# A change to a kernel

A Trainium2 kernel in raw Bass. Each change is traced through the code before it is run; then its result is given, and at the end why.

## The inputs

From the reference program:

~~~python
kernel_name = 'mk_seq_preln_d1_jaxref_r8_c625b3'
~~~

The reference program's inputs, by name, type and shape:

~~~text
L0_attn_x: float32 [4, 1024, 256]
L0_attn_Wqa: float32 [256, 64]
L0_attn_Wqb: float32 [64, 3072]
L0_attn_Wkva: float32 [256, 128]
L0_attn_Wkvb: float32 [64, 4096]
L0_attn_Wout: float32 [2048, 256]
L0_ffn_gate_w: float32 [64, 256]
L0_ffn_mask_up_w: float32 [8, 256, 8]
L0_ffn_gate_proj_w: float32 [8, 176, 256]
L0_ffn_up_proj_w: float32 [8, 176, 256]
L0_ffn_down_proj_w: float32 [8, 256, 176]
L0_ffn_inv_map: int32 [8, 8]
~~~

## The kernel

This version passes the check below. Parts that the changes do not touch are left out, as marked.

~~~python
import numpy as np
import concourse.bass as bass
from concourse import mybir
from contextlib import ExitStack
F32 = mybir.dt.float32
F32R = mybir.dt.float32r
BF16 = mybir.dt.bfloat16
I32 = mybir.dt.int32
ALU = mybir.AluOpType
ACT = mybir.ActivationFunctionType
AX = mybir.AxisListType
B, N, D = 4, 1024, 256
H, NOPE, VD, ROPE = 16, 128, 128, 64
QH = NOPE + ROPE
RANK = 64
P = 128
KC = D // P
NT = N // P
PAIRS = H // 2
# ... lines 20 to 23 left out
GI = G * I
MC = GI // P
GU = 2 * I
GB = 2 * P
QC = 512
NC2 = N // QC
PW = [[(4 * c + j + 1) * P for j in range(4)] for c in range(NC2)]
# ... lines 31 to 34 left out
PARTS = [4, 8]
RING = 5
OB = 4
WQ = 2 * P
def mm(nc, out, lhsT, rhs, start, stop):
    return nc.tensor.matmul(out, lhsT, rhs, start=start, stop=stop, skip_group_check=True)
# ... lines 41 to 49 left out
def attention_prepare(nc, t, ins, block):
    with ExitStack() as ctx:
        def sb(name, shape, dt=F32):
            return ctx.enter_context(nc.sbuf_tensor(name, shape, dt))
        def sem(name):
            return t.sem(name)
# ... lines 56 to 61 left out
        xTh, xTl = sb("xTh", [P, 2, KC, N], F32R), sb("xTl", [P, 2, KC, N], F32R)
        u_rot1, u_rot2 = sb("u_rot1", [P, 2, QC]), sb("u_rot2", [64, 2, QC])
        wqt = sb("wq_turned", [P, 2, 2, ROPE], F32R)
        stats, aggr = sb("stats", [P, B, NT, 6]), sb("aggr", [P, 2, NT, 2])
# ... lines 66 to 145 left out
        HEADS = list(range(4, H)) + [0, 1, 2, 3]
# ... lines 147 to 170 left out
        COUNT = {}
# ... lines 172 to 178 left out
        def before(b, n=1):
# ... lines 180 to 203 left out
        t.last_of = {x[0]: done(x) for order in (TENSOR, VECTOR, SCALAR, POOL) for x in order}
# ... lines 205 to 281 left out
        def _(pe):
# ... lines 283 to 324 left out
            def products(x):
                i = x[1]
                w = heads[:, i, :]
                pe.wait_ge(heads_loaded[i // 4], 32)
                mm(nc, ps[:, bank(x), 0:RANK], w[:, 0:P], w[:, P:P + RANK], True, True)
                return mm(nc, ps[:, bank(x), RANK:RANK + D], w[:, P + RANK:], wout[:, HEADS[i], :], True, True)
            job = {"xT_ps": transpose_x, "proj_ps": project, "values_ps": transpose_values, "prod_ps": products}
# ... lines 332 to 337 left out
        def _(act):
# ... lines 339 to 373 left out
            def products_high(x):
                i = x[1]
                h, at = HEADS[i], bank(PR(i))
# ... lines 377 to 398 left out
            job = {"turned_high": turned_high, "u_high": early_high, "in_high": in_high, "x_normal": normalize, "xT_high": input_high, "xq_high": query_input,
# ... lines 400 to 404 left out
        def _(dve):
# ... lines 406 to 408 left out
            def statistics(x):
                _, b, g = x
                dve.wait_ge(x_loaded[b % 2][g], 16 * (turn(b) // 2 + 1))
                for i in range(4):
                    nc.vector.bn_stats(stats[:, b, 4 * g + i, :], xb[b % 2][:, 4 * g + i, :]).then_inc(bn_done, 1)
# ... lines 414 to 422 left out
            def query_low(x):
                _, b, c = x
                cols = slice(c * QC, (c + 1) * QC)
# ... lines 426 to 445 left out
            def products_low(x):
                i = x[1]
                h, at = HEADS[i], bank(PR(i))
# ... lines 449 to 479 left out
            job = {"turned_low": turned_low, "u_rotated": early_rotated, "u_turned": early_turned,
# ... lines 481 to 483 left out
            for x in VECTOR:
                job[x[0]](x).then_inc(DONE[x[0]], 1)
        @block.gpsimd
        def _(pool):
            def scale(x):
                _, b, g = x
                n, at = COUNT[x], (slice(None), b % 2, slice(4 * g, 4 * g + 4))
                pool.wait_ge(*done(ST(b, g)))
                nc.gpsimd.tensor_scalar(vareps[at], aggr[at][:, :, 1], EPS, None, ALU.add).then_inc(epsilon, 1)
                nc.gpsimd.tensor_scalar(nmean[at], aggr[at][:, :, 0], -1.0, None, ALU.mult)
                pool.wait_ge(epsilon, n)
                nc.gpsimd.tensor_tensor(rstd[at], vareps[at], minus_half[:], ALU.pow).then_inc(root, 1)
# ... lines 496 to 502 left out
            def key_low(x):
                _, b, c = x
                cols = slice(c * QC, (c + 1) * QC)
# ... lines 506 to 513 left out
            job = {"u_added": early_sum, "u_low": lambda x: early_low(nc.gpsimd, x), "scale_ready": scale, "k_added": key_sum, "k_low": key_low}
            nc.gpsimd.memset(minus_half[:], -0.5)
            nc.gpsimd.memset(t.mask[:, 0:N - P], 0.0).then_inc(t.mask_cleared, 1)
            for x in POOL:
                job[x[0]](x).then_inc(DONE[x[0]], 1)
HT, HN = NT // 2, N // 2
WORDS = [5 * KC * GB, 6 * KC * GB]
PIECES = [[(a, min(a + (1024 if a < 2048 else 512), w)) for a in (0, 1024, 2048, 2560) if a < w] for w in WORDS]
FIRST_QUAD, SECOND_QUAD = (0, 2, 1), (1, 0, 2, 3)
# ... lines 523 to 531 left out
def router_state(t, ins, sb, sem):
# ... lines 533 to 538 left out
    t.stats, t.aggr, t.rstd = sb("f_stats", [P, HT, 6]), sb("f_aggr", [P, HT, 2]), sb("f_rstd", [P, HT])
# ... lines 540 to 548 left out
    t.xTh, t.xTl, t.sT = t.qh, t.ql, t.xq
# ... lines 550 to 554 left out
    t.xn_ready, t.xT_ps, t.xT_h, t.xT_l = sem("f_xn_ready"), sem("f_xT_ps"), sem("f_xT_h"), sem("f_xT_l")
    t.lg_ps, t.lg_sub, t.lg_exp, t.w_sel = sem("logits_ps"), sem("logits_shifted"), sem("logits_exp"), sem("w_selected")
    t.wT_ps, t.wT_sb = sem("wselT_ps"), sem("wselT_sb")
    t.fl_ps, t.fl_sub, t.fl_exp = sem("flat_ps"), sem("flat_shifted"), sem("flat_exp")
    t.soft_rdy, t.sT_ps, t.sT_rdy = sem("soft_ready"), sem("sT_ps"), sem("sT_ready")
    t.first_high, t.first_low = sem("first_quad_high"), sem("first_quad_low")
    t.mu_loaded, t.x2_stored = sem("mask_up_loaded"), sem("x2_stored")
    t.mw_ps, t.mw_h, t.mw_rdy = sem("mw_ps"), sem("mw_high"), sem("mw_ready")
    t.mw_zero, t.mw_l, t.mass_turned, t.mass_kept = sem("mw_zero"), sem("mw_low"), sem("mass_turned"), sem("mass_kept")
# ... lines 564 to 566 left out
def early_experts(nc, t):
    with ExitStack() as ctx:
        def sb(name, shape, dt=F32):
            return ctx.enter_context(nc.sbuf_tensor(name, shape, dt))
        t.wth, t.wtl = [], []
        t.x2.append(sb("x2_1", [P, HT, D]))
        t.mu4 = sb("mu4", [P, KC, G, 4 * GS])
        for q in range(2):
            t.wth.append(sb(f"wth_{q}", [P, WORDS[q]], F32R))
            t.wtl.append(sb(f"wtl_{q}", [P, WORDS[q]], F32R))
        t.x2.append(sb("x2_2", [P, HT, D]))
        t.mwh, t.mw = sb("mwh", [P, 2, MASK_WORDS], F32R), sb("mw", [P, 2, MASK_WORDS], F32R)
    t.raw[0].append(t.raw_third)
    t.raw[1].append(t.v32[:, 1].rearrange("p t c -> p (t c)"))
def half_cols(H):
    return slice(H % 2 * HN, (H % 2 + 1) * HN)
def load_experts(nc, t, ins, q, pieces):
    for (a, b), raw in list(zip(PIECES[q], t.raw[q]))[pieces]:
        nc.sync.dma_start(raw, ins["gate_up"][:, q * WORDS[0] + a:q * WORDS[0] + b]).then_inc(t.gu_loaded[q], 16)
# ... lines 586 to 591 stand in the diff
    return w[q][:, first:first + GB].rearrange("p (u c) -> p u c", u=2)[:, :, rows]
def mask_windows(q):
    pure = [(4 * q + gg, 6 * q + gg, 0, P, 0) for gg in range(4)]
    mixed = {}
    for m, at in [(10, GB)] + [(5, GB + 96)] if q else [(4, GB)]:
        for gg in range(4):
            mixed[m, gg] = (4 * q + gg, m, 0, 48, at)
        for g, rows, _ in MEMBERS[m]:
            mixed[m, g % 4] = (g, m, min(rows.start, P - 48), 48, at)
# ... lines 601 to 606 left out
        for g, m, first, width, at in mask_windows(q):
# ... lines 608 to 614 left out
def mask_low(nc, t, q, bank):
    nc.vector.wait_ge(t.mw_h, q + 1)
    nc.vector.scalar_tensor_tensor(out=t.mw[:, q, mask_words(q)], in0=bank[:, mask_words(q)], scalar=t.hl_sign[:, 1:2],
                                   in1=t.mwh[:, q, mask_words(q)].bitcast(F32), op0=ALU.mult, op1=ALU.add)        .then_inc(t.mw_l, 1)
# ... lines 619 to 621 left out
def mask_spread(nc, t, q):
    nc.gpsimd.wait_ge(t.mw_l, q + 1)
    nc.gpsimd.wait_ge(t.mw_zero, 2 * q + 2)
    copied = MASK_DONE[4] if q else 0
    for m in (5, 6, 7, 8, 9, 10) if q else range(5):
        for g, rows, _ in MEMBERS[m]:
            row = slice(32 * (g % 4), 32 * (g % 4) + 32)
            if m in MIXED:
                at = GB + 96 if m == 5 else GB
                first = rows.start - min(rows.start, P - 48)
# ... lines 632 to 642 left out
    to = t.mass_dram[H % 2].rearrange("g (t a i) -> a (g t) i", a=4, i=32)
    for a in range(4):
        nc.sync.dma_start(to[a], t.massT[32 * a:32 * a + 32, :]).then_inc(t.mass_kept, 16)
def first_quad_high(nc, t, n):
    (a, b), raw = PIECES[0][n], t.raw[0][n]
    nc.scalar.wait_ge(t.gu_loaded[0], 16 * len(PIECES[0]))
    nc.scalar.copy(t.wth[0][:, a:b], raw).then_inc(t.first_high, 1)
def first_quad_low(nc, t, n):
    (a, b), raw = PIECES[0][n], t.raw[0][n]
    nc.vector.wait_ge(t.first_high, FIRST_QUAD.index(n) + 1)
    nc.vector.tensor_tensor(t.wtl[0][:, a:b], raw, t.wth[0][:, a:b].bitcast(F32), ALU.subtract).then_inc(t.first_low, 1)
def load_router(nc, t, ins):
    nc.sync.dma_start(t.x2[0][:], t.x2_dram.rearrange("b (t p) d -> b p t d", p=P)[0][:, 0:HT, :])\
        .then_inc(t.x2_loaded[0], 16)
    nc.sync.dma_start(t.gw_raw[:], ins["gate_w"]).then_inc(t.r_loaded, 16)
    nc.sync.dma_start(t.hl_sign[:], ins["hl_sign"]).then_inc(t.r_loaded, 16)
    nc.sync.dma_start(t.eid[:], ins["eid"]).then_inc(t.r_loaded, 16)
    nc.sync.dma_start(t.inv_raw[:], ins["inv_map"].partition_broadcast(P)).then_inc(t.r_loaded, 16)
# ... lines 661 to 666 left out
def router_tensor(nc, t, H, part, bank):
    pe = nc.tensor
    if part in (0, 1):
        k, xn = part, t.xn_others if H else t.xn_first
        if k == 0:
            pe.wait_ge(t.xn_ready, HT * (H + 1))
            if H >= 1:
                pe.wait_ge(t.sT_rdy, 2 * H)
        elif H >= 1:
            pe.wait_ge(t.xT_l, 2 * H + 1)
        for i in range(HT):
            last = pe.transpose(bank[:, i * P:(i + 1) * P], xn[:, i, k * P:(k + 1) * P], t.ident[:])
        last.then_inc(t.xT_ps, 1)
    elif part == 2:
        pe.wait_ge(t.xT_l, 2 * H + 2)
        if H == 0:
            pe.wait_ge(t.gw_l, 1)
        for i in range(HT):
            tok = slice(H % 2 * HN + i * P, H % 2 * HN + (i + 1) * P)
            for k in range(KC):
                mm(nc, bank[:, 2 * i * E:2 * (i + 1) * E], t.xTh[:, k, tok],
                   t.gw[:, k].rearrange("p a e -> p (a e)"), k == 0, False)
                last = mm(nc, bank[:, 2 * i * E:(2 * i + 1) * E], t.xTl[:, k, tok], t.gw[:, k, 0], False, k == KC - 1)
        last.then_inc(t.lg_ps, 1)
    elif part == 3:
        pe.wait_ge(t.w_sel, H + 1)
        for i in range(HT // 2):
            last = pe.transpose(bank[:, i * P:(i + 1) * P], t.wsel[:, 2 * i:2 * i + 2, :].rearrange("p t e -> p (t e)"),
                                t.ident[:])
        last.then_inc(t.wT_ps, 1)
    elif part == 4:
        pe.wait_ge(t.wT_sb, H + 1)
        for i in range(HT):
            last = mm(nc, bank[:, i * E:(i + 1) * E], t.wselT[:, i // 2, :], t.onehot[:, i % 2, :], True, True)
        last.then_inc(t.fl_ps, 1)
    else:
        q = part - 5
        if q == 0:
            pe.wait_ge(t.soft_rdy, 4 * H + 4)
        else:
            pe.wait_ge(t.sT_rdy, 2 * H + 1)
        for i in range(HT):
            src = t.sst[:, i * G + 4 * q:i * G + 4 * q + 4, :].rearrange("p g s -> p (g s)")
            last = pe.transpose(bank[:, i * P:(i + 1) * P], src, t.ident[:])
        last.then_inc(t.sT_ps, 1)
def router_scalar(nc, t, H, part, bank):
    act = nc.scalar
    if part in (0, 1):
        act.wait_ge(t.xT_ps, 2 * H + part + 1)
        act.copy(t.xTh[:, part, half_cols(H)], bank).then_inc(t.xT_h, 1)
# ... lines 717 to 722 left out
    elif part == 4:
        act.wait_ge(t.fl_sub, H + 1)
# ... lines 725 to 728 left out
def router_vector(nc, t, H, part, bank):
# ... lines 730 to 738 left out
    if part == 0:
        dve.wait_ge(t.x2_loaded[H % 3], 16 * (H // 3 + 1))
        for i in range(HT):
            dve.bn_stats(t.stats[:, i, :], t.x2[H % 3][:, i, :]).then_inc(t.st1, 1)
# ... lines 743 to 745 left out
        for i in range(HT):
            dve.bn_aggr(t.aggr[:, i, :], t.stats[:, i, :]).then_inc(t.st2, 1)
    elif part in (1, 2):
        k = part - 1
        dve.wait_ge(t.xT_h, 2 * H + k + 1)
        dve.tensor_tensor(t.xTl[:, k, half_cols(H)], bank, t.xTh[:, k, half_cols(H)].bitcast(F32),
                          ALU.subtract).then_inc(t.xT_l, 1)
# ... lines 753 to 773 left out
    elif part == 6:
# ... lines 775 to 785 left out
        dve.tensor_tensor(lgf, lgf, t.r8[:].unsqueeze(2).to_broadcast([P, HT * G, GS]), ALU.subtract)\
            .then_inc(t.fl_sub, 1)
# ... lines 788 to 820 left out
    to = t.xn_others if H else t.xn_first
    nc.gpsimd.tensor_scalar(to[:, i, :], t.x2[H % 3][:, i, :], t.aggr[:, i, 0:1], t.rstd[:, i:i + 1], ALU.subtract,
                            ALU.mult).then_inc(t.xn_ready, 1)
def attention(nc, t, ins, block):
    with ExitStack() as ctx:
        def sb(name, shape, dt=F32):
            return ctx.enter_context(nc.sbuf_tensor(name, shape, dt))
        def sem(name):
            return t.sem(name)
        qh, ql, rot1, mask = t.qh, t.ql, t.rot1, t.mask
        pT = [sb("pT_first", [P, 2, BLOCKS[0], 4 * S32]), None]
        probs = sb("probs", [P, RING, N])
        pT[1] = sb("pT_second", [P, 2, BLOCKS[1], 4 * S32])
        acc = sb("acc", [P, 2, NT, D])
        o32 = sb("o32", [P, NC2, QC])
        oh, ol = sb("oh", [P, N], F32R), sb("ol", [P, N], F32R)
        rot2 = sb("rot2", [64, 2, QC])
        vrep = sb("vrep", [P, 2, N // S32, RANK])
        nmax, lsum, linv = sb("nmax", [P, 2, 2, 4]), sb("lsum", [P, 2, 2, 4]), sb("linv", [P, 2, 32])
        linv_t = sb("linv_t", [P, 2, 32])
        linv_b = sb("linv_b", [P, 2, QC])
        banks = ctx.enter_context(nc.psum_tensor("aps", [P, 8, 512], F32))
        sps = banks[:].rearrange("p b n -> p (b n)")
        wq_loaded = [sem("wq_even_loaded"), sem("wq_odd_loaded")]
        wq_kept = [sem("wq_0_kept"), sem("wq_1_kept")]
        keys_loaded = [sem("keys_even_loaded"), sem("keys_odd_loaded")]
        values_loaded = [sem("values_even_loaded"), sem("values_odd_loaded")]
        acc_loaded = [sem("x_even_loaded"), sem("x_odd_loaded")]
        x2_stored, mask_loaded, mask_cleared = t.x2_stored, t.mask_loaded, t.mask_cleared
# ... lines 850 to 857 left out
        pv_done = sem("pv_done")
        o_sb, o_high, o_low = sem("o_in_sbuf"), sem("o_high"), sem("o_low")
        y_ps, y_added = sem("y_ps"), sem("y_added")
# ... lines 861 to 866 left out
        def PV(c, part):
            return ("p", c, part)
        def Y(c, i):
            return ("y", c, i)
# ... lines 871 to 892 left out
        def O(c):
            return ("o", c)
        def OHIGH(c):
            return ("ohigh", c)
        def OLOW(c):
            return ("olow", c)
        def ACC(c, i):
            return ("acc", c, i)
# ... lines 901 to 940 left out
        AFTER_EXPERTS = [x for x in VECTOR if x[0] == "max" and x[1] == 1][2]
        def R(part):
            return ("router", part)
        LAST = B * PAIRS
# ... lines 945 to 958 stand in the diff
            if x[0] in ("q", "raw", "sw", "rot", "high", "low"):
                return 1 if x[1] == 0 else 0
            if x[0] in ("s", "max", "exp", "tr"):
                return 0
            if x[0] in ("y", "acc"):
# ... lines 964 to 978 left out
        def scalar_body(r):
            return body(SCALAR, SCALAR_FIRST, SCALAR_LAST, r)
        def pool_body(r):
            return [] if r < 0 else body(POOL, POOL_FIRST, POOL_LAST, r)
        def sync_body(r):
            return body(SYNC, SYNC_FIRST, SYNC_LAST, r)
        SS = [x for x in TENSOR if x[0] == "s"]
        COUNT, KINDS = {}, {}
# ... lines 987 to 993 stand in the diff
            return COUNT[x, r]
        def of(kind, x):
            return (kind,) + x[1:]
        def at_pair(x, pair):
            return count(x, pair - age(x))
        def last_of(kind, c, pair):
            return max(at_pair(x, pair) for x in TENSOR + VECTOR + SCALAR if x[0] == kind and x[1] == c)
# ... lines 1001 to 1005 left out
        def rot_slot(x, r):
            return (count(of("raw", x), r) - 1) % 2
        def bank_of(x, r):
            return (BANK_LAST if r == LAST else BANK_FIRST if r == 0 else BANK)[x]
        def banks_of(x, r):
            if x[0] == "p":
# ... lines 1012 to 1018 stand in the diff
            users = set()
            for bank in banks_of(x, r):
                n = USERS[bank].index((x, r))
# ... lines 1022 to 1027 left out
        def rotate(eng, x, r):
            _, c, a = x
            n, k = count(x, r), rot_slot(x, r)
            cols = slice(c * QC, (c + 1) * QC)
            eng.wait_ge(q_swapped[k], 32 * ((count(of("raw", x), r) + 1) // 2))
            eng.tensor_tensor(rot2[:, k, :], rot2[:, k, :], t.sinT[:, cols], ALU.mult).then_inc(q_turned, 1)
            eng.tensor_tensor(rot1[0:64, k, :], rot1[0:64, k, :], t.cosT[0:64, cols], ALU.mult).then_inc(q_turned, 1)
            eng.wait_ge(q_turned, 2 * n)
            eng.tensor_tensor(rot1[0:64, k, :], rot1[0:64, k, :], rot2[:, k, :], ALU.add).then_inc(q_add, 1)
        def query_low(eng, x, r):
            _, c, a = x
            cols = slice(c * QC, (c + 1) * QC)
            eng.wait_ge(q_high, count(HIGH(c, a), r))
# ... lines 1041 to 1046 left out
        def _(sp):
            def keep_inverses(x, r):
                c, pair = x[1], r + age(x)
                if pair > 0:
                    sp.wait_ge(o_sb, at_pair(O(c), pair - 1))
                sp.wait_ge(l_turned, count(INV(c), r))
# ... lines 1053 to 1060 left out
            def swap(x, r):
                k = rot_slot(x, r)
                sp.wait_ge(q_raw, count(of("raw", x), r))
                sp.dma_start(rot2[0:32, k, :], rot1[32:64, k, :]).then_inc(q_swapped[k], 16)
                sp.dma_start(rot2[32:64, k, :], rot1[0:32, k, :]).then_inc(q_swapped[k], 16)
            def load_wq(pair):
                sp.dma_start(t.wqs[:, pair % 2].bitcast(F32), t.wq_dram[pair % PAIRS]).then_inc(wq_loaded[pair % 2], 16)
            def queries_of_second_half(pair):
                sp.wait_ge(q_ps, max(at_pair(Q(1, a), pair) for a in range(2)))
            def scores_of(pair):
                sp.wait_ge(s_ready, max(last_of("s", c, pair) for c in range(NC2)))
            def load_keys(b, n, half):
                keys, cols = (t.kTh, t.kTl, t.xq)[n], slice(half * QC, (half + 1) * QC)
# ... lines 1074 to 1078 left out
            def load_acc(b, n):
                tiles = slice(2 * n, 2 * n + 2)
                sp.dma_start(acc[:, 1 - b % 2, tiles, :], x_v[b][:, tiles, :]).then_inc(acc_loaded[b % 2], 16)
            def store_acc(b, n):
                tiles = slice(2 * n, 2 * n + 2)
                sp.dma_start(x2_v[b][:, tiles, :], acc[:, 1 - b % 2, tiles, :]).then_inc(x2_stored, 16)
            def all_added(pair):
                for c in range(NC2):
                    sp.wait_ge(y_added, last_of("acc", c, pair))
            def after_job(r, n):
                b, k = divmod(r, PAIRS)
                if r == 0:
                    if n == 1:
# ... lines 1092 to 1094 left out
                        for k in range(2):
                            sp.dma_start(t.wq_dram[k], t.wqs[:, k].bitcast(F32)).then_inc(wq_kept[k], 16)
# ... lines 1097 to 1112 left out
                if b in (1, 2) and n == 5 and 3 <= k <= 6:
                    sp.wait_ge(x2_stored, 64 * b)
                    load_acc(b + 1, k - 3)
                if r == LAST - PAIRS:
                    if n == 1:
                        sp.wait_ge(x2_stored, 64)
# ... lines 1119 to 1123 left out
            job = {"spw": keep_inverses, "spr": spread_inverses, "sw": swap}
            for kind in ("proj_ps", "u_low", "x_normal", "scale_ready", "prod_low", "rope_low"):
                sp.wait_ge(*t.last_of[kind])
            for r in BODIES:
                if 1 <= r and r + 1 < LAST:
# ... lines 1129 to 1131 left out
                    if r == 1:
                        sp.wait_ge(t.wq_stored, 16 * (PAIRS - 2))
# ... lines 1134 to 1140 left out
                if r in (PAIRS + 1, 2 * PAIRS + 1):
                    sp.wait_ge(pv_done, last_of("p", 1, r - 2))
# ... lines 1143 to 1145 left out
                if r == LAST - 1:
                    queries_of_second_half(LAST - 2)
                    load_experts(nc, t, ins, 0, slice(2, 3))
                    sp.wait_ge(pv_done, last_of("p", 0, LAST - 1))
                    sp.dma_start(t.x2[1][:], x2_v[0][:, HT:2 * HT, :]).then_inc(t.x2_loaded[1], 16)
                    sp.dma_start(t.mu4[:], ins["mask_up_w"]).then_inc(t.mu_loaded, 16)
            scores_of(LAST - 1)
            queries_of_second_half(LAST - 1)
            load_experts(nc, t, ins, 1, slice(0, 4))
# ... lines 1155 to 1163 stand in the diff
                def banks_free(x):
                    for bank in banks_of(x, r):
                        if USERS[bank][0] == (x, r):
                            for reader in t.bank_free[bank]:
                                pe.wait_ge(*reader)
                    for y, rr in bank_users(x, r):
                        if y[0] == "s":
                            pe.wait_ge(e_done, count(of("exp", y), rr))
                        elif y[0] == "q":
                            pe.wait_ge(q_raw, count(of("raw", y), rr))
                        elif y[0] == "p":
                            pe.wait_ge(o_sb, count(O(y[1]), rr))
                        elif y[0] == "y":
                            pe.wait_ge(y_added, count(of("acc", y), rr))
# ... lines 1178 to 1184 left out
                def q_job(x):
# ... lines 1186 to 1190 left out
                    else:
                        pe.wait_ge(*t.last_of["prod_low"])
# ... lines 1193 to 1197 left out
                def s_job(x):
# ... lines 1199 to 1203 left out
                    else:
                        pe.wait_ge(q_split, at_pair(LOW(c, a), r))
                    banks_free(x)
                    w, off = PW[c][j], place(c, j)
                    at = at_of(x, r)
                    tok = slice((4 * c + j) * P, (4 * c + j + 1) * P)
# ... lines 1210 to 1217 left out
                def pv_job(x):
                    _, c, part = x
                    pair = r + age(x)
                    if part == 0:
# ... lines 1222 to 1224 left out
                        pe.wait_ge(p_turned, last_of("tr", c, pair))
# ... lines 1226 to 1238 left out
                    last.then_inc(pv_done, 1)
                def y_job(x):
                    _, c, i = x
                    pair = r + age(x)
                    pe.wait_ge(o_low, at_pair(OLOW(c), pair))
                    banks_free(x)
                    for k in range(2):
                        tok = slice((4 * c + 2 * i + k) * P, (4 * c + 2 * i + k + 1) * P)
                        out = banks[:, bank_of(x, r), k * D:(k + 1) * D]
                        for n, (o, w) in enumerate(((oh, t.w2h), (oh, t.w2l), (ol, t.w2h))):
                            last = mm(nc, out, o[:, tok], w[:, pair % PAIRS, :], n == 0, n == 2)
                    last.then_inc(y_ps, 1)
                def router_job(x):
                    part = x[1]
                    if part in (0, 1):
                        banks_free(x)
# ... lines 1255 to 1263 stand in the diff
                run(r)
        @block.scalar
        def _(act):
            def run(r):
                def raw_job(x):
                    _, c, a = x
                    act.wait_ge(q_ps, count(Q(c, a), r))
                    n = count(x, r)
                    if n > 2:
                        y, rr = next(z for z in RAWS if count(*z) == n - 2)
                        act.wait_ge(q_split, count(of("low", y), rr))
                    nc.scalar.copy(rot1[:, rot_slot(x, r), :], banks[:, bank_of(Q(c, a), r), :]).then_inc(q_raw, 1)
                def high_job(x):
                    _, c, a = x
                    pair = r + age(x)
                    act.wait_ge(q_add, count(ROT(c, a), r))
                    if pair > 0:
                        act.wait_ge(s_ready, max(at_pair(y, pair - 1) for y in SS if y[1:3] == (c, a)))
                    nc.scalar.copy(qh[:, a, c * QC:(c + 1) * QC], rot1[:, rot_slot(x, r), :]).then_inc(q_high, 1)
                def exp_job(x):
                    _, c, a, j = x
                    w, at = PW[c][j], at_of(S(c, a, j), r)
                    if r > 0:
                        act.wait_ge(l_inv, at_pair(INV(c), r - 1))
                    before = slot_before(x, r)
                    if before:
                        act.wait_ge(p_turned, count(of("tr", before[0]), before[1]))
                    act.wait_ge(m_ready, count(MAX(c, a, j), r))
# ... lines 1292 to 1294 left out
                def ohigh_job(x):
                    _, c = x
                    pair = r + age(x)
                    act.wait_ge(o_sb, count(O(c), r))
                    if pair > 0:
                        act.wait_ge(y_ps, max(at_pair(Y(c, i), pair - 1) for i in range(2)))
                    nc.scalar.copy(oh[:, c * QC:(c + 1) * QC], o32[:, c, :]).then_inc(o_high, 1)
                def router_job(x):
                    router_scalar(nc, t, 0, x[1], router_bank(x[1]))
                def mask_job(x):
                    mask_high(nc, t, 0, banks[:, BANK_LAST[MASK], :])
                def quad_job(x):
                    act.wait_ge(p_turned, last_of("tr", 1, LAST - 1))
                    act.wait_ge(pv_done, last_of("p", 0, LAST - 1))
                    first_quad_high(nc, t, x[1])
                job = {"raw": raw_job, "high": high_job, "exp": exp_job, "ohigh": ohigh_job, "router": router_job,
# ... lines 1311 to 1317 left out
            act.wait_ge(*t.last_of["prod_ps"])
# ... lines 1319 to 1322 left out
        def _(dve):
            def run(r):
                def max_job(x):
                    _, c, a, j = x
                    at = at_of(S(c, a, j), r)
# ... lines 1328 to 1330 left out
                    dve.wait_ge(s_ready, count(S(c, a, j), r))
# ... lines 1332 to 1335 left out
                def turn_job(x):
                    _, c, a, j = x
                    w = PW[c][j]
                    dve.wait_ge(e_done, count(EXP(c, a, j), r))
                    if r > 0:
                        dve.wait_ge(pv_done, last_of("p", c, r - 1))
                    if r == 0 and c == 1:
                        dve.wait_ge(t.wq_stored, 16 * (PAIRS - 2))
                        for kind in ("proj_ps", "rope_high", "turned_high", "in_high", "k_low", "k_high"):
                            dve.wait_ge(*t.last_of[kind])
# ... lines 1346 to 1348 left out
                def inv_job(x):
                    _, c = x
                    pair = r + age(x)
                    dve.wait_ge(e_done, last_of("exp", c, pair))
# ... lines 1353 to 1356 left out
                    dve.wait_ge(l_inv, count(x, r))
                    nc.vector.transpose(linv_t[:, c, :], linv[:, c, :]).then_inc(l_turned, 1)
                def o_job(x):
                    _, c = x
                    pair = r + age(x)
                    dve.wait_ge(pv_done, last_of("p", c, pair))
                    dve.wait_ge(l_sb[c], 32 * (pair + 1))
                    if pair > 0:
                        dve.wait_ge(o_low, at_pair(OLOW(c), pair - 1))
                    nc.vector.tensor_tensor(by_token(o32[:, c, :]),
                                            banks[:, OB:OB + 4, 0:4 * S32].rearrange("p a (j i) -> p a j i", j=4),
                                            by_token(linv_b[:, c, :]), ALU.mult).then_inc(o_sb, 1)
                def acc_job(x):
# ... lines 1370 to 1375 left out
                    dve.wait_ge(y_ps, count(Y(c, i), r))
                    nc.vector.tensor_tensor(to, banks[:, bank_of(Y(c, i), r), :], to, ALU.add).then_inc(y_added, 1)
# ... lines 1378 to 1382 left out
                def router_job(x):
                    part = x[1]
                    if part == 1:
                        dve.wait_ge(s_ready, max(last_of("s", c, LAST - 1) for c in range(NC2)))
                        dve.wait_ge(m_ready, max(last_of("max", c, LAST - 1) for c in range(NC2)))
# ... lines 1388 to 1391 left out
                def mask_job(x):
# ... lines 1393 to 1395 left out
                job = {"max": max_job, "tr": turn_job, "inv": inv_job, "o": o_job, "acc": acc_job,
# ... lines 1397 to 1408 left out
        def _(pool):
            def run(r):
# ... lines 1411 to 1414 left out
                def olow_job(x):
                    _, c = x
                    cols = slice(c * QC, (c + 1) * QC)
                    pool.wait_ge(o_high, count(OHIGH(c), r))
# ... lines 1419 to 1424 left out
                def zero_job(x):
                    pool.wait_ge(t.first_low, len(PIECES[0]))
                    mask_clear(nc, t, 0)
                job = {"rot": rot_job, "low": low_job, "olow": olow_job, "stats": stats_job, "zero": zero_job}
                for x in pool_body(r):
                    job[x[0]](x)
                    if r == LAST - 1 and x == [y for y in pool_body(r) if y[0:2] == ("low", 1)][-1]:
                        pool.wait_ge(q_ps, max(at_pair(Q(1, a), LAST - PAIRS - 1) for a in range(2)))
                        router_root(nc, t, 0)
                        for i in range(HT):
                            router_norm(nc, t, 0, i)
# ... lines 1436 to 1449 stand in the diff
        sb("filler", [P, EARLY_AT - 2 * SLOTS * HN - MC * D])
# ... lines 1451 to 1456 stand in the diff
        r_bank = banks[:, 7, :]
        def y_of(i):
            return banks[:, 4 + i // 2, i % 2 * D:(i % 2 + 1) * D]
        gu_h, gu_lv, gu_lp = sem("gate_up_high"), sem("gate_up_low_by_vector"), sem("gate_up_low_by_pool")
        d_h, d_l = sem("down_high"), sem("down_low")
        x_loaded, x_stored = t.x2_loaded, [sem(f"f_x_stored_{k}") for k in range(3)]
        mass_loaded = [sem(f"mass_{m}_loaded") for m in range(MC)]
# ... lines 1464 to 1470 stand in the diff
            return range(4 * q, min(4 * q + 4, MC))
        def tok(H):
            return slice(H % 2 * HN, (H % 2 + 1) * HN)
# ... lines 1474 to 1476 left out
        def router_parts(at, n):
            H, m = divmod(n, MC)
# ... lines 1479 to 1484 left out
        def _(sp):
            def half(v, H, tiles=slice(0, HT)):
                first = H % 2 * HT
# ... lines 1488 to 1490 left out
            def store(H, tiles=slice(0, HT)):
                sp.wait_ge(o_ready, HT * H + tiles.stop)
                sp.dma_start(half(out_v, H, tiles), x2[H % 3][:, tiles, :]).then_inc(x_stored[H % 3], 16)
            def spread_mass(H, m):
                if H > 0:
                    sp.wait_ge(weighted, (H - 1) * MC + m + 1)
                for g, rows, _ in MEMBERS[m]:
                    row = t.mass_dram[H % 2, g]
# ... lines 1499 to 1510 stand in the diff
                    if H + 2 < HALVES:
                        sp.wait_ge(x_stored[(H - 1) % 3], 16 * ((H - 1) // 3 + 1))
                        load(H + 2)
                keep_mass(nc, t, H + 1)
                sp.wait_ge(t.mass_kept, 64 * (H + 2))
                for m in range(MC):
# ... lines 1517 to 1523 left out
        @block.tensor
        def _(pe):
            def products(n, u):
                H, m = divmod(n, MC)
                if m == 0:
# ... lines 1529 to 1537 stand in the diff
                if u == 0 and m in (0, 5):
                    pe.wait_ge(t.sT_rdy, 2 * H + (1 if m == 0 else 2))
                if u == 0 and H == 0:
                    pe.wait_ge(t.mw_rdy, MASK_DONE[m])
                for q, e in entries:
                    last = mm(nc, banks[:, 2 * (n % 2) + u, :], t.mwz[q][e][:, u * P:(u + 1) * P], t.sT[:, q, tok(H)],
                              False, (q, e) == entries[-1])
                last.then_inc((gate_ps, up_ps)[u], 1)
            def down(n):
# ... lines 1547 to 1552 stand in the diff
                for i in range(HT):
                    for j, (a, w) in enumerate(((aTh, dh), (aTh, dl), (aTl, dh))):
                        last = mm(nc, y_of(i), a[:, n % SLOTS, i * P:(i + 1) * P], w[:, m, :], m == 0 and j == 0 and i % 2 == 0,
                                  m == MC - 1 and j == 2)
                last.then_inc(d_done, 1)
            def parts(n):
                for H, part in router_parts(PE_AT, n):
                    router_tensor(nc, t, H, part, r_bank)
            for n in range(TOTAL + LAG):
# ... lines 1562 to 1577 stand in the diff
                        soft(n, u)
                    parts(n)
                    if n == 2:
                        pe.wait_ge(gu_lv, 2)
                        pe.wait_ge(gu_lp, 2)
                        mask_products(nc, t, 1, banks[:, 6, :])
                if n >= LAG:
# ... lines 1585 to 1593 stand in the diff
                act.wait_ge(down_loaded, 16)
                m = thirds(q)
                nc.scalar.copy(dh[:, m.start:m.stop, :], raw_d[:, m.start:m.stop, :]).then_inc(d_h, 1)
            def silu(n):
# ... lines 1598 to 1600 left out
                nc.scalar.activation(sg[:, n % SLOTS, :], banks[:, 2 * (n % 2), :], ACT.Silu).then_inc(silu_done, 1)
            def high(n):
                act.wait_ge(act_done, n + 1)
                if n >= SLOTS:
                    act.wait_ge(d_done, n - SLOTS + 1)
                nc.scalar.copy(aTh[:, n % SLOTS, :], act_sb[:, n % SLOTS, :]).then_inc(aT_h, 1)
# ... lines 1607 to 1618 stand in the diff
                if n in (1, 2):
                    down_high(n)
                if n == 2:
                    mask_high(nc, t, 1, banks[:, 6, :])
                parts(n)
            high(TOTAL - 1)
        @block.vector
        def _(dve):
            def second_quad_low():
                for n in (0, 2):
                    (a, b), raw = PIECES[1][n], t.raw[1][n]
                    dve.wait_ge(gu_h, SECOND_QUAD.index(n) + 1)
# ... lines 1631 to 1650 left out
            def add_up(H):
                dve.wait_ge(d_done, (H + 1) * MC)
                for i in range(HT):
                    tile = x2[H % 3][:, i, :]
                    nc.vector.tensor_tensor(tile, y_of(i), tile, ALU.add).then_inc(o_ready, 1)
            def parts(n):
                for H, part in router_parts(DVE_AT, n):
                    router_vector(nc, t, H, part, r_bank)
# ... lines 1659 to 1665 stand in the diff
                if n == 0:
                    down_low(0)
                if n > 0:
                    low(n - 1)
                if n in (2, 3):
                    down_low(n - 1)
                if n == 2:
                    mask_low(nc, t, 1, banks[:, 6, :])
# ... lines 1674 to 1679 left out
        def _(pool):
            def second_quad_low():
                for n in (1, 3):
                    (a, b), raw = PIECES[1][n], t.raw[1][n]
                    pool.wait_ge(gu_h, SECOND_QUAD.index(n) + 1)
# ... lines 1685 to 1712 left out
def build(nc, ins, out):
    with ExitStack() as ctx:
# ... lines 1715 to 1722 left out
        def shared(name, shape, dt=F32):
            return ctx.enter_context(nc.sbuf_tensor(name, shape, dt))
        def sem(name):
            return ctx.enter_context(nc.semaphore(name))
        with nc.sbuf_tensor("raw_numbers", [P, 10 * N], F32) as raw:
            t.early_x = [raw[:, 2 * N * k:2 * N * (k + 1)] for k in range(2)]
            t.early_xn = raw[:, 8 * N:9 * N]
            t.raw = [[raw[:, (4 + q) * N:(5 + q) * N], raw[:, (6 + q) * N:(7 + q) * N],
                      raw[:, (8 + q) * N + HN:(9 + q) * N]] for q in range(2)]
            t.raw[0].pop()
        t.qh, t.ql = shared("qh", [P, 2, N], F32R), shared("ql", [P, 2, N], F32R)
        t.kTh, t.kTl = shared("kTh", [P, 2, N], F32R), shared("kTl", [P, 2, N], F32R)
        t.xq, t.v32 = shared("xq", [P, 2, N], F32R), shared("v32", [P, 2, NT, RANK])
# ... lines 1736 to 1757 stand in the diff
    ang = (np.arange(N, dtype=np.float32)[:, None] * theta[None, :]).astype(np.float64)
    cos, sin = np.cos(ang).T.astype(np.float32), np.sin(ang).T.astype(np.float32)
    p = np.arange(P)
    return {
        "ident": np.eye(P, dtype=np.float32),
        "mask": np.where(p[None, :] > p[:, None], NEG, 0.0).astype(np.float32),
        "cos": np.ascontiguousarray(np.concatenate([cos, cos, np.ones((64, N), np.float32)])),
# ... lines 1765 to 1768 left out
def kernel(L0_attn_x, L0_attn_Wqa, L0_attn_Wqb, L0_attn_Wkva, L0_attn_Wkvb, L0_attn_Wout, L0_ffn_gate_w,
# ... lines 1770 to 1798 left out
    ins, feed = {}, {}
    for k, v in arrays.items():
        ins[k] = nc.dram_tensor(f"in_{k}", v.shape, mybir.dt.from_np(v.dtype), kind="ExternalInput").ap()
# ... lines 1802 to 1806 left out
~~~

## The check

Each version is built for the chip and then run in the instruction-level simulator with its race detector on. The run must end, and the outputs must be finite and agree with the reference within bounds. A version can fail by a data race, a semaphore race, a deadlock, NaN or inf, wrong values, a read of memory that it has not written, or a refusal by the build. The simulator fills memory that was never written with NaN and refuses most reads of bytes that still belong to an earlier tile.

## Change 1, to the kernel above

~~~diff
--- before.py
+++ after.py
@@ -586,6 +586,10 @@
 def columns(w, m, k, u):
     first = ((m % 5 if m < 10 else 5) * KC + k) * GB + u * P
     return w[m // 5 if m < 10 else 1][:, first:first + P]
+def expert_products(nc, t, bank, m, u, cols):
+    for k in range(KC):
+        for j, (x, w) in enumerate(((t.xTh, t.wth), (t.xTh, t.wtl), (t.xTl, t.wth))):
+            mm(nc, bank, columns(w, m, k, u), x[:, k, cols], k == 0 and j == 0, False)
 def both_columns(w, m, k, rows):
     q = 0 if m < 5 else 1
     first = ((m - 5 * q) * KC + k) * GB
@@ -945,14 +949,17 @@
         MASK, STATS, ZERO = ("mask",), ("stats",), ("zero",)
         def QUAD(n):
             return ("quad", n)
-        TENSOR_LAST = [R(0), R(1), PV(1, 0), R(2), Y(0, 0), Y(0, 1)] + [PV(1, n) for n in range(1, PARTS[1])] + \
-            [R(3), R(4), MASK, Y(1, 0), Y(1, 1)]
+        def F(u):
+            return ("first", u)
+        TENSOR_LAST = [R(0), R(1), PV(1, 0), R(2), Y(0, 0), Y(0, 1), PV(1, 1), PV(1, 2), PV(1, 3), PV(1, 4), R(3),
+                       PV(1, 5), R(4), PV(1, 6), PV(1, 7), MASK, F(0), F(1), Y(1, 0), Y(1, 1)]
         VECTOR_LAST = [INV(1), R(1), R(2), STATS, ACC(0, 0), ACC(0, 1), R(3), R(4), R(5), QUAD(0), QUAD(2), QUAD(1),
-                       O(1), R(6), MASK, ACC(1, 0), ACC(1, 1)]
-        SCALAR_LAST = [R(0), R(1), QUAD(0), QUAD(2), QUAD(1), R(2), R(3), OHIGH(1), MASK, R(4)]
-        POOL_LAST = [STATS, OLOW(1), ZERO]
+                       R(6), O(1), R(7), MASK, ACC(1, 0), ACC(1, 1)]
+        SCALAR_LAST = [R(0), R(1), QUAD(0), QUAD(2), QUAD(1), R(2), R(3), R(4), OHIGH(1), MASK]
+        POOL_LAST = [STATS, ZERO, OLOW(1)]
         SYNC_LAST = [KEEP(1), SPREAD(1)]
-        BANK_LAST = {R(0): 2, R(1): 3, R(2): 2, R(3): 3, R(4): 3, MASK: 5, Y(0, 0): 0, Y(0, 1): 1, Y(1, 0): 0, Y(1, 1): 1}
+        BANK_LAST = {R(0): 2, R(1): 3, R(2): 2, R(3): 3, R(4): 3, MASK: 2, Y(0, 0): 0, Y(0, 1): 1, Y(1, 0): 6, Y(1, 1): 4,
+                     F(0): 0, F(1): 1}
         def router_bank(part):
             return banks[:, BANK_LAST[R(part)], :]
         def age(x):
@@ -987,7 +994,7 @@
         for bodies in (tensor_body, vector_body, scalar_body, pool_body, sync_body):
             for r in BODIES:
                 for x in bodies(r):
-                    if x[0] not in ("router", "mask", "stats", "quad", "zero"):
+                    if x[0] not in ("router", "mask", "stats", "quad", "zero", "first"):
                         KINDS[x[0]] = KINDS.get(x[0], 0) + 1
                         COUNT[x, r] = KINDS[x[0]]
         def count(x, r):
@@ -1012,7 +1019,7 @@
                 return range(OB, OB + 4)
             return range(bank_of(x, r), bank_of(x, r) + (2 if x[0] == "s" and x[1] == 1 else 1))
         def takes_banks(x):
-            return x[0] in ("s", "q", "y", "router", "mask") or x[0] == "p" and x[2] == 0
+            return x[0] in ("s", "q", "y", "router", "mask", "first") or x[0] == "p" and x[2] == 0
         USERS = {bank: [(x, r) for r in BODIES for x in tensor_body(r) if takes_banks(x) and bank in banks_of(x, r)]
                  for bank in range(8)}
         def bank_users(x, r):
@@ -1155,9 +1162,13 @@
             sp.wait_ge(t.first_low, len(PIECES[0]))
             sp.dma_start(t.raw_d, ins["down"].rearrange("(m p) d -> p m d", p=P)).then_inc(t.down_loaded, 16)
             keep_mass(nc, t, 0)
-            all_added(LAST - 1)
-            for n in range(4):
-                store_acc(B - 1, n)
+            def finish():
+                all_added(LAST - 1)
+                for n in range(4):
+                    store_acc(B - 1, n)
+            t.finish_attention = finish
+            t.values_read, t.o_read = (pv_done, last_of("p", 1, LAST - 1)), (o_sb, at_pair(O(1), LAST - 1))
+            t.all_added = (y_added, last_of("acc", 1, LAST - 1))
         @block.tensor
         def _(pe):
             def run(r):
@@ -1255,9 +1266,14 @@
                     router_tensor(nc, t, 0, part, router_bank(part))
                 def mask_job(x):
                     pe.wait_ge(t.first_low, len(PIECES[0]))
-                    pe.wait_ge(o_sb, count(O(1), r))
                     mask_products(nc, t, 0, banks[:, BANK_LAST[MASK], :])
-                job = {"q": q_job, "s": s_job, "p": pv_job, "y": y_job, "router": router_job, "mask": mask_job}
+                def first_job(x):
+                    banks_free(x)
+                    pe.wait_ge(t.first_low, len(PIECES[0]))
+                    pe.wait_ge(t.xT_l, 2)
+                    expert_products(nc, t, banks[:, bank_of(x, r), :], 0, x[1], slice(0, HN))
+                job = {"q": q_job, "s": s_job, "p": pv_job, "y": y_job, "router": router_job, "mask": mask_job,
+                       "first": first_job}
                 for x in tensor_body(r):
                     job[x[0]](x)
             for r in BODIES:
@@ -1436,14 +1452,14 @@
             nc.gpsimd.memset(t.minus_half[:], -0.5)
             for r in BODIES:
                 run(r)
-def ffn(nc, t, ins, out):
+def ffn(nc, t, ins, out, block):
     HALVES = 2 * B
     TOTAL, LAG, SLOTS = HALVES * MC, 2, 3
     with ExitStack() as ctx:
         def sb(name, shape, dt=F32):
             return ctx.enter_context(nc.sbuf_tensor(name, shape, dt))
         def sem(name):
-            return ctx.enter_context(nc.semaphore(name))
+            return t.sem(name)
         raw_d, down_loaded = t.raw_d, t.down_loaded
         sb("down_here", [P, MC * D])
         sg, act_sb = sb("sg", [P, SLOTS, HN]), sb("act_sb", [P, SLOTS, HN])
@@ -1451,6 +1467,7 @@
         sb("early", [P, EARLY_WORDS])
         dh, dl = sb("dh", [P, MC, D], F32R), sb("dl", [P, MC, D], F32R)
         aTh, aTl = sb("aTh", [P, SLOTS, HN], F32R), sb("aTl", [P, SLOTS, HN], F32R)
+        sb("behind_turned", [P, 256])
         mass_b = sb("mass_b", [P, MC, HN])
         x2 = t.x2
         banks = ctx.enter_context(nc.psum_tensor("fps", [P, 8, 512], F32))
@@ -1464,7 +1481,6 @@
         gate_ps, up_ps, silu_done, weighted, act_done = (sem("gate_ps"), sem("up_ps"), sem("silu_done"), sem("silu_weighted"),
                                                          sem("act_done"))
         aT_h, aT_l, d_done, o_ready = sem("aT_high"), sem("aT_low"), sem("down_done"), sem("out_ready")
-        block = ctx.enter_context(nc.Block())
         x2_v = t.x2_dram.rearrange("b (t p) d -> b p t d", p=P)
         out_v = out.rearrange("b (t p) d -> b p t d", p=P)
         def thirds(q):
@@ -1499,12 +1515,14 @@
                     sp.dma_start(mass_b[rows, m, :], row.partition_broadcast(rows.stop - rows.start))\
                         .then_inc(mass_loaded[m], 16)
             sp.wait_ge(t.mass_kept, 64)
+            sp.wait_ge(*t.values_read)
             for m in range(4):
                 spread_mass(0, m)
+            t.finish_attention()
             load(2)
-            sp.wait_ge(t.x2_stored, 64 * B)
             for m in range(4, MC):
                 spread_mass(0, m)
+            sp.wait_ge(t.x2_stored, 64 * B)
             for H in range(HALVES - 1):
                 if H > 0:
                     store(H - 1)
@@ -1529,9 +1547,7 @@
                     pe.wait_ge(t.xT_l, 2 * H + 2)
                 if n >= 2:
                     pe.wait_ge((silu_done, act_done)[u], n - 1)
-                for k in range(KC):
-                    for j, (x, w) in enumerate(((t.xTh, t.wth), (t.xTh, t.wtl), (t.xTl, t.wth))):
-                        mm(nc, banks[:, 2 * (n % 2) + u, :], columns(w, m, k, u), x[:, k, tok(H)], k == 0 and j == 0, False)
+                expert_products(nc, t, banks[:, 2 * (n % 2) + u, :], m, u, tok(H))
             def soft(n, u):
                 H, m = divmod(n, MC)
                 entries = SOFT[m]
@@ -1547,6 +1563,8 @@
                 H, m = divmod(n, MC)
                 if H == 0 and m % 4 == 0:
                     pe.wait_ge(d_l, m // 4 + 1)
+                if n == 0:
+                    pe.wait_ge(*t.all_added)
                 if m == 0 and H > 0:
                     pe.wait_ge(o_ready, HT * H)
                 pe.wait_ge(aT_l, n + 1)
@@ -1562,16 +1580,17 @@
                 if n == 1:
                     continue
                 if n == 0:
-                    for k in (0, 1):
-                        products(0, k)
+                    pe.wait_ge(*t.o_read)
+                    router_tensor(nc, t, 0, 5, r_bank)
+                    pe.wait_ge(t.mw_l, 1)
                     products(1, 0)
-                    router_tensor(nc, t, 0, 5, r_bank)
+                    for u in range(2):
+                        soft(0, u)
+                    pe.wait_ge(t.fl_sub, 1)
                     products(1, 1)
-                    for k in (0, 1):
-                        for u in range(2):
-                            soft(k, u)
-                        if k == 0:
-                            router_tensor(nc, t, 0, 6, r_bank)
+                    router_tensor(nc, t, 0, 6, r_bank)
+                    for u in range(2):
+                        soft(1, u)
                 elif n < TOTAL:
                     for u in range(2):
                         products(n, u)
@@ -1585,9 +1604,10 @@
                     down(n - LAG)
         @block.scalar
         def _(act):
-            def second_quad_high():
+            def second_quad_high(pieces):
+                act.wait_ge(*t.values_read)
                 act.wait_ge(t.gu_loaded[1], 16 * len(PIECES[1]))
-                for n in SECOND_QUAD:
+                for n in pieces:
                     (a, b), raw = PIECES[1][n], t.raw[1][n]
                     nc.scalar.copy(t.wth[1][:, a:b], raw).then_inc(gu_h, 1)
             def down_high(q):
@@ -1607,12 +1627,14 @@
             def parts(n):
                 for H, part in router_parts(ACT_AT, n):
                     router_scalar(nc, t, H, part, r_bank)
-            second_quad_high()
             router_scalar(nc, t, 0, 5, r_bank)
+            second_quad_high(SECOND_QUAD[0:2])
             router_scalar(nc, t, 0, 6, r_bank)
+            second_quad_high(SECOND_QUAD[2:4])
             for n in range(TOTAL):
                 silu(n)
                 if n == 0:
+                    act.wait_ge(t.x2_stored, 64 * B)
                     down_high(0)
                 if n > 0:
                     high(n - 1)
@@ -1659,7 +1681,6 @@
                 H, m = divmod(n, MC)
                 if m == 8 and H + 2 < HALVES:
                     router_vector(nc, t, H + 2, 0, r_bank)
-            router_vector(nc, t, 0, 7, None)
             second_quad_low()
             for n in range(TOTAL):
                 gate(n)
@@ -1736,22 +1757,22 @@
         t.cosT, t.mask, t.rot1 = shared("cosT", [P, N]), shared("mask_row", [P, N]), shared("rot1", [P, 2, QC])
         router_state(t, ins, shared, sem)
         t.values_stored, t.mask_loaded, t.mask_cleared = sem("values_stored"), sem("mask_loaded"), sem("mask_cleared")
-        with ExitStack() as sems, ExitStack() as at:
+        with ExitStack() as sems, nc.Block() as block:
             t.sem = lambda name: sems.enter_context(nc.semaphore(name))
-            def sb(name, shape, dt=F32):
-                return at.enter_context(nc.sbuf_tensor(name, shape, dt))
-            with nc.sbuf_tensor("raw_third", [P, 2 * WQ], F32) as raw:
-                t.raw_third = raw[:]
-            with nc.sbuf_tensor("raw_down", [P, MC, D], F32) as raw:
-                t.raw_d = raw[:]
-            t.wqs = sb("wqs", [P, 2, 2, WQ], F32R)
-            t.sinT = sb("sinT", [64, N])
-            t.w2h, t.w2l = sb("w2h", [P, PAIRS, D], F32R), sb("w2l", [P, PAIRS, D], F32R)
-            early_experts(nc, t)
-            block = at.enter_context(nc.Block())
-            attention_prepare(nc, t, ins, block)
-            attention(nc, t, ins, block)
-        ffn(nc, t, ins, out)
+            with ExitStack() as at:
+                def sb(name, shape, dt=F32):
+                    return at.enter_context(nc.sbuf_tensor(name, shape, dt))
+                with nc.sbuf_tensor("raw_third", [P, 2 * WQ], F32) as raw:
+                    t.raw_third = raw[:]
+                with nc.sbuf_tensor("raw_down", [P, MC, D], F32) as raw:
+                    t.raw_d = raw[:]
+                t.wqs = sb("wqs", [P, 2, 2, WQ], F32R)
+                t.sinT = sb("sinT", [64, N])
+                t.w2h, t.w2l = sb("w2h", [P, PAIRS, D], F32R), sb("w2l", [P, PAIRS, D], F32R)
+                early_experts(nc, t)
+                attention_prepare(nc, t, ins, block)
+                attention(nc, t, ins, block)
+            ffn(nc, t, ins, out, block)
 def constants():
     j = np.arange(ROPE // 2)
     theta = (10000.0 ** (-2.0 * j / ROPE)).astype(np.float32)
~~~

### Trace

1. Hunks in order.
- `expert_products`: new helper, the old gate/up matmul loop.
- Last-body lists: new `F(0)`, `F(1)` on banks 0, 1. MASK moves bank 5→2, `Y(1,0)` 0→6, `Y(1,1)` 1→4. `R(7)` joins VECTOR_LAST, `R(6)` precedes `O(1)`, scalar `R(4)` and pool `ZERO` move earlier.
- COUNT skips "first"; `takes_banks` includes it.
- SP: `all_added` and `store_acc` deferred into `finish`; new pairs `values_read`, `o_read`, `all_added`.
- `mask_job` loses its `o_sb` wait; `first_job` added.
- `ffn` shares the block; semaphores via `t.sem`; `behind_turned` [P,256] shifts `mass_b` by 1 KiB.
- ffn SP: `values_read` wait, `finish_attention`, `x2_stored` wait moved later.
- ffn PE: `all_added` wait in `down(0)`; n == 0 reordered with `o_read`, `mw_l`, `fl_sub` waits.
- ffn ACT: `second_quad_high` split, waits `values_read`; `x2_stored` wait before `down_high(0)`.
- ffn DVE: part 7 removed.
- `build`: one block for everything.

2. What left with the block. The main separation between attention and ffn was the block boundary. `aps` and `fps` are each [P,8,512], all of PSUM, so bank k is the same bank in both. `ffn` allocates after `at` closes, over attention's SBUF. Each first ffn access must be ordered after attention's last use of those bytes.

3. Deadlock in the last body? PE `R(4)` waits `wT_sb`; `PV(1,6..7)` follow; DVE `R(6)` precedes `O(1)` and needs `fl_ps` from `R(4)`, which PE issues before `PV(1,7)`. `O(1)` waits `pv_done`, then `OHIGH(1)`, `OLOW(1)`, `Y(1,0)` waiting `o_low`. `F(u)` waits `first_low` 3 (PIECES[0]: WORDS 2560 gives starts 0, 1024, 2048) and `xT_l` 2, both produced before `R(6)` in VECTOR_LAST. DVE `MASK` waits `mw_h` from ACT `MASK`, after `OHIGH(1)`; PE `MASK` precedes the Y jobs. `R(7)` needs ACT `R(4)`, which waits `fl_sub` 1 from `R(6)`. Pool `ZERO` waits `first_low` only. In ffn, PE part 5 waits `soft_rdy` 4, presumably raised in `R(7)`, whose lines are left out. No cycle appears in the printed waits.

4. MASK in bank 2. The previous user is `R(2)` (logits). `mask_job` calls no `banks_free`. PE `R(3)` waits `w_sel` 1, which lies downstream of `lg_sub` and `lg_exp`, so the DVE reader of the logits is done before `MASK` issues. The removed `o_sb` wait guarded bank 5 inside OB..OB+3; bank 2 lies outside 4..7. The exact readers of the logits bank are left out.

5. `F(0)`, `F(1)` in banks 0, 1. Previous users are `Y(0,0)`, `Y(0,1)`; `banks_free` waits `y_added` for a "y" user. The later `soft(0,u)` accumulates with start False into `banks[:, 0+u]`. Between them PE writes banks 6, 4, 7, 2, never 0 or 1. The Trainium skill, PSUM — Partial Sum Buffer, states that a first matmul clears written-bits only in its own bank, so the partial sums survive. Cols `slice(0, HN)` equal `tok(0)`, m = 0: the same product as the removed `products(0, k)`.

6. `Y(1,0)` bank 6, `Y(1,1)` bank 4. The user before them in USERS for these banks is `PV(1,0)`; `banks_free` waits `o_sb` for a "p" user, and `o_low` implies it as well. In ffn, `down(0)` writes `y_of(i)`: i = 0..3 gives banks 4, 4, 5, 5, behind `all_added`. Bank 6 is next written by `mask_products(…, banks[:, 6, :])` at n == 2, issued before `down(0)`. It waits `gu_lv` 2, raised by DVE `second_quad_low`, which stands after `ACC(1,0)` on the vector queue. That page states the VectorE queue is strict FIFO; the second `gu_lv` increment comes three DVE instructions after the read of bank 6. Ordered, provided completion follows that FIFO.

7. ffn n == 0 on PE. Part 5 writes bank 7 after `o_read`, which covers `O(1)` reading 4..7. `products(1,0)` writes bank 2·1+0 = 2 after `mw_l` 1; `mask_low` waits `mw_h`, so both readers of MASK are done. `products(1,1)` writes bank 3 after `fl_sub` 1; that increment's instruction works on `lgf` in SBUF, and the earlier bank read is in left-out lines of part 6 on the same engine. Part 6 waits `sT_rdy` 1 for bank 7. `soft(1,0)` has m = 1 and no `sT_rdy` wait, as in the old order, where `soft(0,0)` already waited 1; m = 5 waits 2. Banks 2, 3 and 7 each have a line.

8. `t.sT = t.xq`. ACT part 5 writes `sT` after `sT_ps`, downstream of PE instructions issued after all score matmuls. The Trainium skill, TensorE: Matmul & The Clock Gate, states matmuls complete in program order, which closes this.

9. SBUF offsets in words from the base of `at`. Attention: `wqs` 1024, `sinT` 1024, `w2h` 2048, `w2l` 2048, ending 6144. `pT_first` starts there; BLOCKS is left out. Early layout: `x2_1` 1024 at 6144, `mu4`, `wth_0`/`wtl_0` 5120, `wth_1`/`wtl_1` 6144, `x2_2` 1024, mask words. ffn: `down_here` 11·256 = 2816, `sg` to 4352, `act_sb` to 5888, filler to EARLY_AT.
- `raw_d` covers 0..2816, including 768 words of `w2h`, which `Y(1,i)` still reads at pair 31 % 8 = 7, words 2048+1792 = 3840..4096. No overlap, and that load is unchanged.
- `sg` slot 0 is 2816..3328, slot 2 is 3840..4352. `silu(0)` follows `gate_ps`, raised after the Y matmuls on PE. Ordered.

10. `x2_2` and `wth_1`. With `pT_first`, `probs` (5120), `pT_second` in sequence, the early buffers overlie them. `second_quad_high` waits `values_read`, freeing `pT_second`; `load(2)` comes after `values_read` and `all_added` on SP. If `x2_2` reached into `acc`, the four `store_acc` DMAs just issued could still be reading; the old code also had `load(2)` before the `x2_stored` wait. `mwh`/`mw` follow `x2_2` and are written in the last attention body in the passing code while `acc` slot 1−3%2 = 0 is live, so `x2_2` ends below live `acc` unless `acc` lies wholly below it. A causal `pT_second` is the larger one, pointing to the first case; sizes are left out.

11. `dh`, `dl`, `aTh`, `aTl`, `mass_b`. `down_high(0)` waits `x2_stored` 256 = 16·4·4, fitting `dh` over `acc`. `down_low` follows it through `d_h`; `high(0)` follows on ACT. `mass_b` lies 2816·2 + 1536·2 + 256 = 8960 words past `early`. From `acc` attention holds 4096 + 1024 + 2048 + 1024 = 8192 words to the end of `rot2`, then `vrep` 2·32·64 = 4096, small tiles 160, `linv_b` 1024. Spreads m = 0..3 (2048 words) wait `values_read`, matching `vrep`, read by PV. They are safe only if `mass_b` starts past `ol`, 7168 words after `acc`. Spreads m ≥ 4 follow `all_added`, which implies `O(1)` has read `linv_b`. The 256-word pad fits this placement; the offset of `early` against `acc` is left out.

12. Build. All ffn semaphores now coexist with attention's; 44 shared, 48 prepare, 35 attention, 28 ffn, against the 256 on the core, of which some are reserved. ffn's own SBUF layout grows 1 KiB; the total cannot be formed. `finish` is set when the attention SP function is traced, before ffn's. `x2_stored` at 256 is its full count, so unambiguous.

13. Weighing. No printed line yields a certain fault. The possible ones, in order met: a race between early `spread_mass` and live attention tiles (step 11), `load(2)` against `store_acc` (step 10), bank 6 resting on queue order (step 6). The riskiest new access is `spread_mass(0, 0..3)`, closed by `sp.wait_ge(*t.values_read)` if the layout is as inferred. The forecast is a pass, with a data race the likeliest alternative.

Verdict before the run: it passes the check (chance of passing: 57 in 100).

### Result

The version read memory that it had not written, or went out of bounds.

~~~text
RuntimeError: Attempt to read data for psum tensor fps (id: 3) accessed memory that's potentially conflicting with
  - aps (line 846, 
~~~

## Trying a fix

The message names a read through `fps` of bytes that still belong to `aps`, the tensor allocated on line 846 of the failing version; the rest is cut. Both are [P, 8, 512] and cover the same banks. The change lets `first_job` put the gate and up products of half 0, m = 0 into banks 0 and 1 through `aps`. In ffn, `soft(0, u)` then accumulates with start False into `banks[:, u, :]` of `fps`, and `silu(0)` reads that bank 0. No `fps` write with start True comes between, since the old `products(0, k)` is gone. Step 5 of the trace followed bits and order, not ownership. A repair must carry the open sums under one tensor. Handing the attention tensor to ffn does this for every bank and keeps the early products; no other PSUM sum crosses in the printed lines.

~~~diff
--- before.py
+++ after.py
@@ -845,4 +845,5 @@
         linv_b = sb("linv_b", [P, 2, QC])
         banks = ctx.enter_context(nc.psum_tensor("aps", [P, 8, 512], F32))
+        t.banks = banks
         sps = banks[:].rearrange("p b n -> p (b n)")
         wq_loaded = [sem("wq_even_loaded"), sem("wq_odd_loaded")]
@@ -1471,5 +1472,5 @@
         mass_b = sb("mass_b", [P, MC, HN])
         x2 = t.x2
-        banks = ctx.enter_context(nc.psum_tensor("fps", [P, 8, 512], F32))
+        banks = t.banks
         r_bank = banks[:, 7, :]
         def y_of(i):
~~~

With one handle the accumulation and the activation read bytes of the tensor that wrote them, at the same addresses, shape and dtype. Using a handle after its context closes is already done with `t.wth` and `t.x2` from `early_experts`. No later PSUM allocation is printed in ffn, and no space or semaphore is added. The remaining risk is a race that the first message hid, in the reused SBUF of `mass_b` or `dh`, or around banks 2, 3 and 6; a pass is more likely. Chance of passing: 72 in 100.

The patched version passed the check.

The run confirms that one tensor object for the open sums removes the refused read; nothing was run on a chip. By the printed lines the patch changes no access, address or wait: it renames the owner, so what a chip would do stays as it was, and only the checker sees a difference. The change keeps its early products. What it gives up is lifetime: ffn uses a tensor whose allocation has closed, so allocating it in `build` around both functions would be sounder.

## Why change 1 failed

The rule comes from the check: most reads of bytes written under one tensor's name through another are refused, and an accumulating matmul or a copy out counts as a read. Before the change ffn's own `products(0, k)` opened both banks with start True.

Only the checker objects (chip not run): the Trainium skill, PSUM — Partial Sum Buffer, states that written-bits belong to physical PSUM and are shared by aliasing tensors.

The trace in hindsight. Step 5 visited the exact pair and closed it on the wrong test: "never 0 or 1 … so the partial sums survive." That holds for the physical written-bits, but it takes for granted that a sum begun under one tensor may be continued under another. Step 2 asked only for order at each first access, never for a writer under the same name. Step 13's "No printed line yields a certain fault" is false for the same reason: the lines that make the fault were all printed.

Step 6 rests on a condition, "provided completion follows that FIFO", which the trace leaves unproved. The word sums of steps 9 and 11 recount correctly, given MC = 11 and S32 = 32, which are not printed. The accesses behind the possible races of steps 6, 10 and 11 stand unchanged in the patched version; the detector reported no race there, which is no proof for the chip.

To carry over. When a write and a later read of the same bytes come to stand in different functions, check that both go through the same tensor object. For an open accumulation group, that means the start-True writer, each start-False matmul that adds to its sums and the copy out. The same physical bank under a second allocation counts, for the simulator, as another tile's data.
